# A change to a kernel

A Trainium2 kernel in Tile for eight cores. Each change is traced through the code before it is run; then its result is given, and at the end why.

## The inputs

From the reference program:

~~~python
kernel_name = 'mk_hybrid_d1_jaxref_r8_67dea5'
~~~

The reference program's inputs, by name, type and shape, before any split over the cores:

~~~text
L0_attn_a_x: bfloat16 [8, 512, 128]
L0_attn_a_Wi: bfloat16 [128, 512]
L0_attn_a_bi: bfloat16 [512]
L0_attn_a_Wx: bfloat16 [256, 384]
L0_attn_a_bx: bfloat16 [384]
L0_attn_a_Wdt: bfloat16 [64, 256]
L0_attn_a_bdt: bfloat16 [256]
L0_attn_a_A_log: bfloat16 [256, 64]
L0_attn_a_Dp: bfloat16 [256]
L0_attn_a_Wo: bfloat16 [256, 128]
L0_attn_a_bo: bfloat16 [128]
L0_attn_a_gamma: bfloat16 [128]
L0_attn_a_beta: bfloat16 [128]
L0_attn_b_Lambda_re: bfloat16 [64]
L0_attn_b_Lambda_im: bfloat16 [64]
L0_attn_b_B: bfloat16 [64, 128, 2]
L0_attn_b_C: bfloat16 [128, 64, 2]
L0_attn_b_D: bfloat16 [128]
L0_attn_b_log_step: bfloat16 [64, 1]
L0_ffn_Wg: bfloat16 [128, 8]
L0_ffn_W1: bfloat16 [8, 128, 256]
L0_ffn_W2: bfloat16 [8, 128, 256]
L0_ffn_W3: bfloat16 [8, 256, 128]
~~~

## The kernel

This version passes the check below.

~~~python
import math
import concourse.bass as bass
import concourse.tile as tile
from concourse import mybir
BF = mybir.dt.bfloat16
FP16 = mybir.dt.float16
F32 = mybir.dt.float32
I32 = mybir.dt.int32
ALU = mybir.AluOpType
ACT = mybir.ActivationFunctionType
L, D, DI, NS = 512, 128, 256, 64
NCH, CT = 4, 128
CHUNKS = ((0, 128), (128, 128), (256, 128), (384, 128))
SEG = 129
NAA = 4
UE = 16 * SEG
NE, HID = 8, 256
TWO_PI = 2.0 * math.pi
MAGIC = 12582912.0
def input_shard_spec():
    return {"L0_attn_a_x": (("core_a", "core_b", "hbm"), None, None)}
def kernel(tc, ins, outs):
    nc = tc.nc
    V, S, P, T, SY = nc.vector, nc.scalar, nc.gpsimd, nc.tensor, nc.sync
    g = {k[3:]: v for k, v in ins.items()}
    out = outs[0]
    from contextlib import ExitStack
    with ExitStack() as es, nc.allow_non_contiguous_dma(reason="small parameter loads"):
        cst = es.enter_context(tc.tile_pool(name="cst", bufs=1))
        big = es.enter_context(tc.tile_pool(name="big", bufs=2))
        dr = es.enter_context(tc.tile_pool(name="dr", bufs=1, space=bass.MemoryType.DRAM))
        psY = es.enter_context(tc.tile_pool(name="psY", bufs=2, space=bass.MemoryType.PSUM))
        psM = es.enter_context(tc.tile_pool(name="psM", bufs=6, space=bass.MemoryType.PSUM))
        def ct(shape, dt, name):
            return cst.tile(shape, dt, name=name)
        def mm_ps(shape=None, dt=F32):
            return psM.tile(shape or [128, 512], dt, name="psm")
        man = es.enter_context(tc.manual_schedule(engines={mybir.EngineType.Activation, mybir.EngineType.DVE,
                                                           mybir.EngineType.Pool, mybir.EngineType.PE, mybir.EngineType.SP}))
        x_sb = ct([128, NCH, D], BF, "x_sb")
        xr = g["attn_a_x"][0].rearrange("(c p) d -> p c d", p=128)
        wi = ct([128, 4 * 128], BF, "wi")
        wx = ct([128, 2, 384], BF, "wx")
        wdt = ct([64, DI], BF, "wdt")
        bi = ct([128, 4], BF, "bi")
        bx = ct([128, 3], BF, "bx")
        bxB = ct([64, 1], BF, "bxB")
        bdt = ct([128, 2], BF, "bdt")
        bdt2 = ct([128, 4], BF, "bdt2")
        dp = ct([128, 2], BF, "dp")
        alog = ct([128, 2, NS], BF, "alog")
        lp = ct([128, 3], BF, "lp")
        wo = ct([128, 2, D], BF, "wo")
        borow = ct([1, D], BF, "borow")
        gam = ct([128, D], BF, "gam")
        bet = ct([128, D], BF, "bet")
        dvec = ct([128, 1], BF, "dvec")
        w1 = ct([128, NE, HID], BF, "w1")
        w2 = ct([128, NE, HID], BF, "w2")
        w3 = ct([128, NE, 2, D], BF, "w3")
        wg = ct([128, NE], BF, "wg")
        bsb = ct([128, 2 * D], BF, "bsb")
        csb = ct([128, 2 * NS], BF, "csb")
        wof = ct([128, 2, D], F32, "wof")
        borf = ct([1, D], F32, "borf")
        onesf = ct([1, 128], F32, "onesf")
        def colvec(eng, t, src):
            eng.dma_start(out=t[:], in_=src[:].rearrange("(k p) -> p k", p=128))
        SY.dma_start(out=x_sb[:, 0:1, :], in_=xr[:, 0:1, :])
        S.dma_start(out=wi[:], in_=g["attn_a_Wi"][:, :])
        S.dma_start(out=wx[:], in_=g["attn_a_Wx"][:, :].rearrange("(k p) n -> p k n", p=128))
        colvec(SY, bi, g["attn_a_bi"])
        SY.dma_start(out=wdt[:], in_=g["attn_a_Wdt"][:, :])
        colvec(SY, bx, g["attn_a_bx"])
        colvec(SY, bdt, g["attn_a_bdt"])
        SY.dma_start(out=bxB[:], in_=g["attn_a_bx"][64:128].unsqueeze(1))
        for half in range(2):
            SY.dma_start(out=bdt2[64 * half:64 * half + 64, :], in_=g["attn_a_bdt"][:].rearrange("(b p) -> p b", p=64))
        SY.dma_start(out=x_sb[:, 1:4, :], in_=xr[:, 1:4, :])
        SY.dma_start(out=bet[:], in_=g["attn_a_beta"][:].unsqueeze(0).broadcast_to([128, D]))
        def tabs(name):
            S.preload_act_table_set(name)
        EXPT, SILU, SPLUS = "natural_log_exp_and_others", "silu_and_others", "softplus"
        ident = ct([128, 128], FP16, "ident")
        identf = ct([128, 128], F32, "identf")
        ones_f = ct([128, 128], BF, "ones_f")
        a_f = ct([128, 2, NS], F32, "a_f")
        DG0 = 32
        alog2 = ct([128, 4, NS], BF, "alog2")
        dgA = ct([128, 4, NS - DG0, 64], FP16, "dgA")
        dd = ct([128, 4, L], FP16, "dd")
        ident2 = ct([128, 64], FP16, "ident2")
        wdt2 = ct([64, 4, 2, 64], BF, "wdt2")
        V.memset(ones_f[:], 1.0)
        P.dma_start(out=alog[:], in_=g["attn_a_A_log"][:, :].rearrange("(h p) n -> p h n", p=128))
        P.affine_select(out=identf[:], in_=ones_f[:], pattern=[[-1, 128]], base=0, channel_multiplier=1,
                        compare_op=ALU.is_equal, fill=0.0)
        for half in range(2):
            P.dma_start(out=alog2[64 * half:64 * half + 64], in_=g["attn_a_A_log"][:, :].rearrange("(b p) n -> p b n", p=64))
        P.tensor_copy(out=ident[:], in_=identf[:])
        P.tensor_tensor(out=ident2[:], in0=ident[:, 0:64], in1=ident[:, 64:128], op=ALU.add)
        AAs = [ct([128, UE], F32, f"AA{i}") for i in range(NAA)]
        for a_ in AAs:
            P.memset(a_[:].rearrange("p (n t) -> p n t", t=SEG)[:, :, 0:1], 0.0)
        def sm(name, w=1):
            return ct([128, w], F32, "s5_" + name)
        lre, step, th, rho = sm("lre"), sm("step"), sm("th"), sm("rho")
        cs = sm("cs", 2)
        rrs = [sm("rr0"), sm("rr1")]
        xn = ct([128, NCH, D], F32, "xn")
        xb = ct([128, NCH, D], F32, "xb")
        delta = ct([128, 2, L], F32, "delta")
        u = ct([128, 2, L], F32, "u")
        g1 = ct([128, 2, L], F32, "g1")
        g2 = ct([128, 2, L], F32, "g2")
        bdram = dr.tile([NS, L], F32, name="bdram")
        outc = ct([128, NCH, D], BF, "outc")
        cy = ct([128, 2, NS], F32, "cy")
        xp = es.enter_context(tc.tile_pool(name="xp", bufs=3, reuse_waits="tile"))
        pro_es = ExitStack()
        pro = pro_es.enter_context(tc.tile_pool(name="pro", bufs=1))
        def pt(shape, dt, name):
            return pro.tile(shape, dt, name=name)
        mvs = pt([128, NCH, 2], F32, "mv")
        xnh = pt([128, L], FP16, "xnh")
        xnl = pt([128, L], FP16, "xnl")
        xs = pt([128, 2, L], F32, "xs")
        xsh = pt([128, 2, L], FP16, "xsh")
        xsl = pt([128, 2, L], FP16, "xsl")
        sres = pt([128, 2, L], F32, "sres")
        cf = pt([128, 2, L], F32, "cf")
        dB = pt([64, L], FP16, "dB")
        Bh = pt([64, CT], FP16, "Bh")
        Bl = pt([64, CT], FP16, "Bl")
        Bf = pt([64, L], F32, "Bf")
        eps = ct([128, 1], F32, "eps")
        V.memset(eps[:], 1e-5)
        def rstd(var, n):
            lv = xp.tile([128, n], F32, name=f"lv{n}")
            r = xp.tile([128, n], F32, name=f"rs{n}")
            S.activation(out=lv[:], in_=var, func=ACT.Ln, bias=eps[:])
            S.activation(out=r[:], in_=lv[:], func=ACT.Exp, scale=-0.5)
            return r
        def drain(*gs):
            for g_ in gs:
                for _ in g_:
                    pass
        def diag_build():
            a_2 = pt([128, 4, NS - DG0], F32, "a_2")
            a_hi = pt([128, 4, NS - DG0], FP16, "a_hi")
            a_s = pt([128, 4, NS - DG0], F32, "a_s")
            S.activation(out=a_2[:], in_=alog2[:, :, DG0:NS], func=ACT.Exp)
            yield
            P.tensor_scalar(out=a_2[:], in0=a_2[:], scalar1=-1.0, scalar2=-60000.0, op0=ALU.mult, op1=ALU.max)
            P.tensor_copy(out=a_hi[:], in_=a_2[:])
            P.tensor_copy(out=a_s[0:64], in_=a_hi[0:64])
            P.tensor_tensor(out=a_s[64:128], in0=a_2[64:128], in1=a_hi[64:128], op=ALU.subtract)
            yield
            W = 8
            for j in range(0, NS - DG0, W):
                for b in range(4):
                    P.tensor_tensor(out=dgA[:, b, j:j + W, :], in0=ident2[:].unsqueeze(1).broadcast_to([128, W, 64]),
                                    in1=a_s[:, b, j:j + W].unsqueeze(2).broadcast_to([128, W, 64]), op=ALU.mult)
                    if b % 2 == 1:
                        yield
        def p_inproj(blk, t0, n):
            ps = mm_ps([128, n])
            T.matmul(ps[:], wi[:, blk * 128:(blk + 1) * 128], xnh[:, t0:t0 + n], start=True, stop=False)
            T.matmul(ps[:], wi[:, blk * 128:(blk + 1) * 128], xnl[:, t0:t0 + n], start=False, stop=True)
            return ps
        def xdbl(lo, hi, t0, n):
            ps = mm_ps([128, n])
            i = 0
            for t_ in (xsh, xsl):
                for k in range(2):
                    T.matmul(ps[:hi - lo], wx[:, k, lo:hi], t_[:, k, t0:t0 + n], start=(i == 0), stop=(i == 3))
                    i += 1
            return ps
        def front(c0, n, extra_silu):
            t0, n_ = 128 * c0, 128 * n
            ts = slice(t0, t0 + n_)
            st = pt([128, n, 6], F32, f"st{c0}")
            for c in range(n):
                V.bn_stats(out=st[:, c, :], in_=x_sb[:, c0 + c, :])
            for c in range(n):
                V.bn_aggr(out=mvs[:, c0 + c, :], in_=st[:, c, :])
            r = rstd(mvs[:, c0:c0 + n, 1], n)
            if extra_silu:
                yield
                yield
            else:
                S.activation(out=a_f[:], in_=alog[:], func=ACT.Exp)
                tabs(SILU)
            psT = mm_ps([128, n_])
            for c in range(n):
                V.tensor_scalar(out=xn[:, c0 + c, :], in0=x_sb[:, c0 + c, :], scalar1=mvs[:, c0 + c, 0:1], scalar2=r[:, c:c + 1],
                                op0=ALU.subtract, op1=ALU.mult)
                T.transpose(psT[:, c * 128:(c + 1) * 128], xn[:, c0 + c, :], identf[:])
            yield
            if extra_silu:
                S.activation(out=xnh[:, ts], in_=psT[:], func=ACT.Copy)
                yield
            else:
                V.tensor_copy(out=xnh[:, ts], in_=psT[:])
            V.tensor_tensor(out=xnl[:, ts], in0=psT[:], in1=xnh[:, ts], op=ALU.subtract)
            pss = [p_inproj(blk, t0, n_) for blk in range(2)]
            if not extra_silu:
                V.tensor_copy(out=wdt2[:], in_=wdt[:].rearrange("p (b m) -> p b m", b=4).unsqueeze(2).broadcast_to([64, 4, 2, 64]))
            yield
            if extra_silu:
                tabs(SILU)
            for blk in range(2):
                S.activation(out=xs[:, blk, ts], in_=pss[blk][:], func=ACT.Silu, bias=bi[:, blk:blk + 1])
            if extra_silu:
                for blk in range(2):
                    ps = p_inproj(2 + blk, 0, L)
                    S.activation(out=sres[:, blk, :], in_=ps[:], func=ACT.Silu, bias=bi[:, 2 + blk:3 + blk])
                for j in range(2):
                    S.activation(out=cs[:, j:j + 1], in_=rrs[j][:], func=ACT.Sin)
                tabs(EXPT)
            else:
                tabs(SPLUS)
            yield
            for blk in range(2):
                V.tensor_copy(out=xsh[:, blk, ts], in_=xs[:, blk, ts])
            for blk in range(2):
                V.tensor_tensor(out=xsl[:, blk, ts], in0=xs[:, blk, ts], in1=xsh[:, blk, ts], op=ALU.subtract)
            psd = xdbl(0, 64, t0, n_)
            psb = xdbl(64, 128, t0, n_)
            yield
            V.tensor_scalar(out=dB[:, ts], in0=psd[0:64, :], scalar1=bx[0:64, 0:1], scalar2=None, op0=ALU.add)
            S.activation(out=Bf[:, ts], in_=psb[0:64, :], func=ACT.Identity, bias=bxB[:])
            if not extra_silu:
                V.tensor_copy(out=Bh[:], in_=Bf[:, ts])
                V.tensor_tensor(out=Bl[:], in0=Bf[:, ts], in1=Bh[:], op=ALU.subtract)
            SY.dma_start(out=bdram[:, ts], in_=Bf[:, ts])
            psx = []
            for h in range(2):
                ps = mm_ps([128, n_])
                T.matmul(ps[:], wdt[:, h * 128:(h + 1) * 128], dB[:, ts], start=True, stop=True)
                psx.append(ps)
            if extra_silu:
                tabs(SPLUS)
            for h in range(2):
                S.activation(out=delta[:, h, ts], in_=psx[h][:], func=ACT.Softplus, bias=bdt[:, h:h + 1])
            for b in range(4):
                ps = mm_ps([128, n_])
                T.matmul(ps[:], wdt2[:, b].rearrange("p r m -> p (r m)"), dB[:, ts], start=True, stop=True)
                S.activation(out=dd[:, b, ts], in_=ps[:], func=ACT.Softplus, bias=bdt2[:, b:b + 1])
            tabs(EXPT)
            yield
            if extra_silu:
                yield
            for h in range(2):
                V.tensor_tensor(out=u[:, h, ts], in0=delta[:, h, ts], in1=xs[:, h, ts], op=ALU.mult)
        def late_loads():
            colvec(SY, dp, g["attn_a_Dp"])
            for half in range(2):
                ps_ = slice(64 * half, 64 * half + 64)
                SY.dma_start(out=lp[ps_, 0:1], in_=g["attn_b_Lambda_re"][:].unsqueeze(1))
                SY.dma_start(out=lp[ps_, 1:2], in_=g["attn_b_Lambda_im"][:].unsqueeze(1))
                SY.dma_start(out=lp[ps_, 2:3], in_=g["attn_b_log_step"][:, :])
            SY.dma_start(out=gam[:], in_=g["attn_a_gamma"][:].unsqueeze(0).broadcast_to([128, D]))
            SY.dma_start(out=dvec[:], in_=g["attn_b_D"][:].unsqueeze(1))
            SY.dma_start(out=borow[:], in_=g["attn_a_bo"][:].unsqueeze(0))
            SY.dma_start(out=wo[:], in_=g["attn_a_Wo"][:, :].rearrange("(k p) n -> p k n", p=128))
            for half in range(2):
                ps_ = slice(64 * half, 64 * half + 64)
                SY.dma_start(out=bsb[ps_, :], in_=g["attn_b_B"][:, :, :].rearrange("p h r -> p (h r)"))
            SY.dma_start(out=csb[:], in_=g["attn_b_C"][:, :, :].rearrange("h p r -> h (p r)"))
            SY.dma_start(out=wg[:], in_=g["ffn_Wg"][:, :])
        def w_loads():
            SY.dma_start(out=w1[:], in_=g["ffn_W1"][:, :, :].rearrange("e c h -> c e h"))
            SY.dma_start(out=w2[:], in_=g["ffn_W2"][:, :, :].rearrange("e c h -> c e h"))
            SY.dma_start(out=w3[:], in_=g["ffn_W3"][:, :, :].rearrange("e (b p) c -> p e b c", p=128))
        def angles():
            P.tensor_scalar(out=lre[:], in0=lp[:, 0:1], scalar1=-1e-4, scalar2=None, op0=ALU.min)
            S.activation(out=step[:], in_=lp[:, 2:3], func=ACT.Exp)
            yield
            S.activation(out=rho[:], in_=lre[:], func=ACT.Exp, scale=step[:])
            P.tensor_tensor(out=th[:], in0=lp[:, 1:2], in1=step[:], op=ALU.mult)
            for j, off in ((0, 0.25), (1, 0.0)):
                kk, rr = sm(f"kk{j}"), rrs[j]
                P.tensor_scalar(out=kk[:], in0=th[:], scalar1=1.0 / TWO_PI, scalar2=off, op0=ALU.mult, op1=ALU.add)
                P.tensor_scalar(out=kk[:], in0=kk[:], scalar1=MAGIC, scalar2=None, op0=ALU.add)
                P.tensor_scalar(out=kk[:], in0=kk[:], scalar1=-MAGIC, scalar2=None, op0=ALU.add)
                P.tensor_scalar(out=rr[:], in0=th[:], scalar1=off * TWO_PI, scalar2=None, op0=ALU.add)
                P.tensor_scalar(out=kk[:], in0=kk[:], scalar1=-TWO_PI, scalar2=None, op0=ALU.mult)
                P.tensor_tensor(out=rr[:], in0=rr[:], in1=kk[:], op=ALU.add)
                P.tensor_scalar(out=rr[:], in0=rr[:], scalar1=3.1415925, scalar2=-3.1415925, op0=ALU.min, op1=ALU.max)
        def late_prologue():
            for h in range(2):
                ps = xdbl(128 + 128 * h, 256 + 128 * h, 0, L)
                yield
                S.activation(out=cf[:, h, :], in_=ps[:], func=ACT.Identity, bias=bx[:, 1 + h:2 + h])
            yield
            for h in range(2):
                P.tensor_tensor(out=g1[:, h, :], in0=cf[:, h, :], in1=sres[:, h, :], op=ALU.mult)
                yield
            for h in range(2):
                V.scalar_tensor_tensor(out=g2[:, h, :], in0=xs[:, h, :], scalar=dp[:, h:h + 1], in1=sres[:, h, :],
                                       op0=ALU.mult, op1=ALU.mult)
                yield
            P.tensor_tensor(out=xb[:], in0=x_sb[:], in1=bet[:].unsqueeze(1).broadcast_to([128, NCH, D]), op=ALU.add)
            P.tensor_copy(out=wof[:], in_=wo[:])
            P.tensor_copy(out=borf[:], in_=borow[:])
            P.memset(onesf[:], 1.0)
        ubs, hhs, bosd, ypd, X = {}, {}, {}, {}, {}
        units = []
        for ci, (t0, n_) in enumerate(CHUNKS):
            nq = UE // (n_ + 1)
            for q in range(NS // nq):
                for h in range(2):
                    units.append((ci, t0, n_, nq, q * nq, h))
        NU = len(units)
        first_of = {}
        for i, x_ in enumerate(units):
            first_of.setdefault(x_[0], i)
        def v3(t, n_):
            return t[:].rearrange("p (n t) -> p n t", t=SEG)
        def bos_load(qi):
            ci, t0, n_, nq, n0, h = units[qi]
            t = big.tile([128, nq, n_], F32, name="bos")
            SY.dma_start(out=t[:], in_=bdram[n0:n0 + nq, t0:t0 + n_].unsqueeze(0).broadcast_to([128, nq, n_]))
            bosd[ci, n0] = t
        def halfrange(s):
            qi, p = s // 2, s % 2
            nq = units[qi][3]
            return qi, p, range(p * nq // 2, (p + 1) * nq // 2)
        def exps(s):
            if s >= 2 * NU:
                return
            qi, p, jr = halfrange(s)
            ci, t0, n_, nq, n0, h = units[qi]
            AA = AAs[qi % NAA]
            if n0 >= (DG0 if ci == 0 else 48) and s != 15:
                for j in range(jr[0], jr[-1] + 1, 4):
                    pe = mm_ps([128, 4, CT])
                    for m in range(4):
                        for s2 in range(2):
                            T.matmul(pe[64 * s2:64 * s2 + 64, m, :], dgA[:, 2 * h + s2, n0 - DG0 + j + m, :], dd[:, 2 * h + s2, t0:t0 + n_],
                                     start=True, stop=True)
                    S.activation(out=v3(AA, n_)[:, j:j + 4, 1:SEG], in_=pe[:], func=ACT.Exp)
                return
            for j in jr:
                S.activation(out=v3(AA, n_)[:, j, 1:SEG], in_=delta[:, h, t0:t0 + n_], func=ACT.Exp, scale=a_f[:, h, n0 + j:n0 + j + 1])
        bps = []
        def bcast_first():
            for j in range(4):
                ps = mm_ps([128, 4, 128])
                for m in range(4):
                    n = 4 * j + m
                    T.matmul(ps[:, m, :], ident[0:64, n:n + 1].broadcast_to([64, 128]), Bh[:], start=True, stop=False)
                    T.matmul(ps[:, m, :], ident[0:64, n:n + 1].broadcast_to([64, 128]), Bl[:], start=False, stop=True)
                bps.append(ps)
        def ubm(s):
            if s >= 2 * NU:
                return
            qi, p, jr = halfrange(s)
            ci, t0, n_, nq, n0, h = units[qi]
            if p == 0:
                ubs[qi] = big.tile([128, UE], F32, name="ub")
            ub = ubs[qi]
            uu = u[:, h, t0:t0 + n_].unsqueeze(1)
            a, b = jr[0], jr[-1] + 1
            if qi < 2:
                for j in range(2 * p, 2 * p + 2):
                    V.tensor_tensor(out=v3(ub, n_)[:, 4 * j:4 * j + 4, 1:SEG], in0=bps[j][:], in1=uu.broadcast_to([128, 4, n_]), op=ALU.mult)
            else:
                (V if qi < 3 else P).tensor_tensor(out=v3(ub, n_)[:, a:b, 1:SEG], in0=bosd[ci, n0][:, a:b, :], in1=uu.broadcast_to([128, b - a, n_]), op=ALU.mult)
            if p == 0:
                if ci > 0:
                    P.tensor_copy(out=v3(ub, n_)[:, :, 0], in_=cy[:, h, n0:n0 + nq])
                else:
                    (V if qi < 4 else P).memset(v3(ub, n_)[:, :, 0:1], 0.0)
        def scan(s, part=0, parts=1):
            qi, p, jr = halfrange(s)
            ci, t0, n_, nq, n0, h = units[qi]
            if p == 0 and part == 0:
                hhs[qi] = big.tile([128, UE], F32, name="hh")
            hh = hhs[qi]
            w = UE // 2 // parts
            sl = slice(p * UE // 2 + part * w, p * UE // 2 + (part + 1) * w)
            V.tensor_tensor_scan(out=hh[:, sl], data0=AAs[qi % NAA][:, sl], data1=ubs[qi][:, sl], initial=0.0, op0=ALU.mult, op1=ALU.add)
        def ymm(s, part=0, parts=1):
            if s < 0:
                return
            qi, p, jr = halfrange(s)
            ci, t0, n_, nq, n0, h = units[qi]
            hh = hhs[qi]
            a, b = jr[0], jr[-1] + 1
            k_ = len(jr) // parts
            jr = jr[part * k_:(part + 1) * k_]
            first = first_of[ci] == qi and p == 0 and part == 0
            last = p == 1 and (qi + 1 == NU or units[qi + 1][0] != ci)
            if first:
                yp = psY.tile([128, 2, 128], F32, name="yp")
                for k in range(n_ // 128):
                    ypd[t0 // 128 + k] = (yp, 128 * k)
            ypt = ypd[t0 // 128][0]
            if ci < NCH - 1 and p == 1 and part == parts - 1:
                P.tensor_copy(out=cy[:, h, n0:n0 + nq], in_=v3(hh, n_)[:, :, n_])
            for n in jr:
                T.matmul(ypt[:, h, 0:n_], identf[:], v3(hh, n_)[:, n, 1:SEG], start=(first and n == 0), stop=(last and n == nq - 1))
        def s5_consts(G):
            COS = ct([128, L], F32, "COS")
            SIN = ct([128, L], F32, "SIN")
            dgD = ct([128, 128], F32, "dgD")
            rho_t = ct([128, CT], F32, "rho_t")
            bbT = ct([128, 2, 128], F32, "bbT")
            ccT = ct([128, 2, 128], F32, "ccT")
            X["s5"] = (COS, SIN, bbT, ccT, dgD, rho_t)
            G.memset(COS[:, 0:1], 1.0)
            G.memset(SIN[:, 0:1], 0.0)
            cc = ct([128, 10, 2], F32, "s5_cc")
            G.tensor_copy(out=cc[:, 0, :], in_=cs[:])
            tq = ct([128, 2, 256], F32, "s5t")
            t3 = ct([128, 2], F32, "s5s")
            n_ = 1
            for k in range(9):
                ck, sk = cc[:, k, 0:1], cc[:, k, 1:2]
                S.activation(out=tq[:, 0, :n_], in_=SIN[:, :n_], func=ACT.Copy, scale=sk)
                S.activation(out=tq[:, 1, :n_], in_=COS[:, :n_], func=ACT.Copy, scale=sk)
                V.tensor_tensor(out=t3[:], in0=cc[:, k, :], in1=sk.broadcast_to([128, 2]), op=ALU.mult)
                yield
                V.scalar_tensor_tensor(out=COS[:, n_:2 * n_], in0=COS[:, :n_], scalar=ck, in1=tq[:, 0, :n_], op0=ALU.mult, op1=ALU.subtract)
                V.scalar_tensor_tensor(out=SIN[:, n_:2 * n_], in0=SIN[:, :n_], scalar=ck, in1=tq[:, 1, :n_], op0=ALU.mult, op1=ALU.add)
                V.scalar_tensor_tensor(out=cc[:, k + 1, 0:1], in0=ck, scalar=ck, in1=t3[:, 1:2], op0=ALU.mult, op1=ALU.subtract)
                V.tensor_tensor(out=cc[:, k + 1, 1:2], in0=t3[:, 0:1], in1=t3[:, 0:1], op=ALU.add)
                n_ *= 2
                yield
            fre, fim, nr, ni, den, t_ = sm("fre"), sm("fim"), sm("nr"), sm("ni"), sm("den"), sm("t_")
            lim = sm("lim")
            G.tensor_copy(out=lim[:], in_=lp[:, 1:2])
            G.tensor_tensor(out=nr[:], in0=cs[:, 0:1], in1=rho[:], op=ALU.mult)
            G.tensor_scalar(out=nr[:], in0=nr[:], scalar1=-1.0, scalar2=None, op0=ALU.add)
            G.tensor_tensor(out=ni[:], in0=cs[:, 1:2], in1=rho[:], op=ALU.mult)
            G.tensor_tensor(out=den[:], in0=lre[:], in1=lre[:], op=ALU.mult)
            G.tensor_tensor(out=t_[:], in0=lim[:], in1=lim[:], op=ALU.mult)
            G.tensor_tensor(out=den[:], in0=den[:], in1=t_[:], op=ALU.add)
            yield
            V.reciprocal(out=den[:], in_=den[:])
            yield
            t2 = sm("t2")
            G.tensor_tensor(out=t_[:], in0=ni[:], in1=lim[:], op=ALU.mult)
            G.tensor_tensor(out=t2[:], in0=nr[:], in1=lre[:], op=ALU.mult)
            G.tensor_tensor(out=fre[:], in0=t2[:], in1=t_[:], op=ALU.add)
            G.tensor_tensor(out=fre[:], in0=fre[:], in1=den[:], op=ALU.mult)
            G.tensor_tensor(out=t_[:], in0=nr[:], in1=lim[:], op=ALU.mult)
            G.tensor_tensor(out=t2[:], in0=ni[:], in1=lre[:], op=ALU.mult)
            G.tensor_tensor(out=fim[:], in0=t2[:], in1=t_[:], op=ALU.subtract)
            G.tensor_tensor(out=fim[:], in0=fim[:], in1=den[:], op=ALU.mult)
            co = ct([128, 4], F32, "s5_co")
            for ps_, cols in ((slice(0, 64), (fre, (fim, -1.0), fim, fre)), (slice(64, 128), (fim, fre, (fre, -1.0), fim))):
                for j, it in enumerate(cols):
                    if isinstance(it, tuple):
                        G.tensor_scalar(out=co[ps_, j:j + 1], in0=it[0][ps_, :], scalar1=it[1], scalar2=None, op0=ALU.mult)
                    else:
                        G.tensor_copy(out=co[ps_, j:j + 1], in_=it[ps_, :])
            yield
            b3 = bsb[:].rearrange("p (h r) -> p h r", r=2)
            psbb = mm_ps([128, 2, 128])
            bbs = []
            for j in range(2):
                t1 = ct([128, D], F32, f"s5b{j}")
                bb = ct([128, D], F32, f"s5bb{j}")
                V.tensor_scalar(out=t1[:], in0=b3[:, :, 0], scalar1=co[:, 2 * j:2 * j + 1], scalar2=None, op0=ALU.mult)
                V.scalar_tensor_tensor(out=bb[:], in0=b3[:, :, 1], scalar=co[:, 2 * j + 1:2 * j + 2], in1=t1[:], op0=ALU.mult, op1=ALU.add)
                T.transpose(psbb[:, j, :], bb[:], identf[:])
            yield
            yield
            V.tensor_copy(out=bbT[:], in_=psbb[:])
            c3 = csb[:].rearrange("h (p r) -> h p r", r=2)
            c2 = ct([128, 2, 2, NS], F32, "c2")
            G.tensor_copy(out=c2[:, 0, 0, :], in_=c3[:, :, 0])
            G.tensor_scalar(out=c2[:, 0, 1, :], in0=c3[:, :, 1], scalar1=-1.0, scalar2=None, op0=ALU.mult)
            G.tensor_copy(out=c2[:, 1, 0, :], in_=c2[:, 0, 1, :])
            G.tensor_scalar(out=c2[:, 1, 1, :], in0=c3[:, :, 0], scalar1=-1.0, scalar2=None, op0=ALU.mult)
            pscc = mm_ps([128, 2, 128])
            for j in range(2):
                T.transpose(pscc[:, j, :], c2[:, j].rearrange("p a n -> p (a n)"), identf[:])
            V.tensor_scalar(out=dgD[:], in0=identf[:], scalar1=dvec[:], scalar2=None, op0=ALU.mult)
            P.tensor_copy(out=rho_t[:], in_=rho[:].broadcast_to([128, CT]))
            yield
            yield
            V.tensor_copy(out=ccT[:], in_=pscc[:])
        def chain(cs_, E, late=False):
            nc_ = len(cs_)
            R = range(nc_)
            def wt(shape, dt, name):
                return [wk.tile(shape, dt, name=f"{name}{i}") for i in R]
            def xt(shape, dt, name):
                return [xp.tile(shape, dt, name=f"{name}{i}") for i in R]
            def stats(ts_):
                mv = xp.tile([128, nc_, 2], F32, name=f"mv_{nc_}")
                st = wk.tile([128, nc_, 6], F32, name=f"st_{nc_}")
                for i in R:
                    V.bn_stats(out=st[:, i, :], in_=ts_[i][:])
                for i in R:
                    V.bn_aggr(out=mv[:, i, :], in_=st[:, i, :])
                return mv
            def norm(ts_, mv, r, name):
                o = wt([128, D], F32, name)
                for i in R:
                    V.tensor_scalar(out=o[i][:], in0=ts_[i][:], scalar1=mv[:, i, 0:1], scalar2=r[:, i:i + 1], op0=ALU.subtract, op1=ALU.mult)
                return o
            def tsl(i):
                return slice(cs_[i] * CT, (cs_[i] + 1) * CT)
            y1 = wt([128, 2, CT], F32, "y1")
            for i in R:
                yp, off = ypd[cs_[i]]
                V.tensor_tensor(out=y1[i][:], in0=yp[:, :, off:off + 128], in1=g1[:, :, tsl(i)], op=ALU.mult)
            yield
            for i in R:
                E.tensor_tensor(out=y1[i][:], in0=y1[i][:], in1=g2[:, :, tsl(i)], op=ALU.add)
            pz = [mm_ps([128, D]) for i in R]
            for i in R:
                T.matmul(pz[i][:], onesf[:], borf[:], start=True, stop=False)
                for h in range(2):
                    T.matmul(pz[i][:], y1[i][:, h, :], wof[:, h, :], start=False, stop=(h == 1))
            yield
            yield
            z = xt([128, D], F32, "z")
            for i in R:
                V.tensor_tensor(out=z[i][:], in0=pz[i][:], in1=xn[:, cs_[i], :], op=ALU.add)
            mv = stats(z)
            yield
            r = rstd(mv[:, :, 1], nc_)
            if E is P:
                yield
            zn = norm(z, mv, r, "zn")
            yield
            x1 = xt([128, D], F32, "x1")
            for i in R:
                E.tensor_tensor(out=zn[i][:], in0=zn[i][:], in1=gam[:], op=ALU.mult)
                E.tensor_tensor(out=x1[i][:], in0=zn[i][:], in1=xb[:, cs_[i], :], op=ALU.add)
            yield
            X[cs_[0], 1] = x1
            mv = stats(x1)
            yield
            def ffn(xin, mv, k):
                r = rstd(mv[:, :, 1], nc_)
                tail = E is V
                if tail:
                    tabs(SILU)
                if E is P:
                    yield
                xf = norm(xin, mv, r, "xf")
                pst = [mm_ps([128, 128]) for i in R]
                for i in R:
                    T.transpose(pst[i][:], xf[i][:], identf[:])
                yield
                xh, xl = xt([128, 128], FP16, "xh"), xt([128, 128], FP16, "xl")
                for i in R:
                    V.tensor_copy(out=xh[i][:], in_=pst[i][:])
                    V.tensor_tensor(out=xl[i][:], in0=pst[i][:], in1=xh[i][:], op=ALU.subtract)
                psl = mm_ps([128, 2, NE])
                for i in R:
                    T.matmul(psl[:, i, :], xh[i][:], wg[:], start=(i == 0), stop=False)
                    T.matmul(psl[:, i, :], xl[i][:], wg[:], start=False, stop=(i == nc_ - 1))
                yield
                m8, lgm = xt([128, 8], F32, "m8"), xt([128, NE], F32, "lgm")
                th_, em, hd, wv = wt([128, NE], F32, "th"), xt([128, NE], F32, "em"), xt([128, 1], F32, "hd"), xt([128, NE], F32, "wv")
                V.max(out=m8[0][:], in_=psl[:, 0, :])
                V.tensor_scalar(out=lgm[0][:], in0=psl[:, 0, :], scalar1=m8[0][:, 0:1], scalar2=None, op0=ALU.subtract)
                V.tensor_scalar(out=hd[0][:], in0=m8[0][:, 0:1], scalar1=m8[0][:, 1:2], scalar2=0.5, op0=ALU.subtract, op1=ALU.mult)
                V.tensor_scalar(out=em[0][:], in0=psl[:, 0, :], scalar1=m8[0][:, 1:2], scalar2=0.5, op0=ALU.is_ge, op1=ALU.mult)
                def gate():
                    S.activation(out=th_[0][:], in_=lgm[0][:], func=ACT.Tanh, bias=hd[0][:])
                def weights():
                    V.scalar_tensor_tensor(out=wv[0][:], in0=th_[0][:], scalar=1.0, in1=em[0][:], op0=ALU.add, op1=ALU.mult)
                def mmj(w_, j):
                    pg = mm_ps()
                    for m in range(4):
                        e, b = 2 * j + m // 2, m % 2
                        T.matmul(pg[:, m * 128:(m + 1) * 128], w_[:, e, b * 128:(b + 1) * 128], xh[0][:], start=True, stop=(k == 3))
                        if k == 1:
                            T.matmul(pg[:, m * 128:(m + 1) * 128], w_[:, e, b * 128:(b + 1) * 128], xl[0][:], start=False, stop=True)
                    return pg
                if not tail:
                    hs_ = [mmj(w1, j) for j in range(4)]
                hid = wt([128, NE, 2, 128], FP16, "hid")
                se = wt([128, NE, D], FP16, "se")
                pso = {}
                i = 0
                def silu(j, psh):
                    if late and k == 3:
                        if j == 0:
                            X["shl"] = big.tile([128, 16, CT], F32, name="bos")
                        t = X["shl"][:, 4 * j:4 * j + 4, :].rearrange("p a t -> p (a t)")
                    else:
                        t = w1p.tile([128, 512], F32, name=f"sh{j}")[:]
                    S.activation(out=t, in_=psh[:], func=ACT.Silu)
                    return t
                def fin(j, t, psg):
                    V.tensor_tensor(out=hid[0][:, 2 * j:2 * j + 2].rearrange("p e b t -> p (e b t)"), in0=psg[:], in1=t, op=ALU.mult)
                def w3pair(j):
                    pe_ = mm_ps([128, 2, D])
                    for m in range(2):
                        for b in range(2):
                            T.matmul(pe_[:, m, :], hid[0][:, 2 * j + m, b, :], w3[:, 2 * j + m, b, :], start=(b == 0), stop=(b == 1))
                    return pe_
                def wspair(j, pe_):
                    t = se[0][:, 2 * j:2 * j + 2, :]
                    if j % 2 == 1:
                        V.tensor_tensor(out=t, in0=pe_[:], in1=wv[0][:, 2 * j:2 * j + 2].unsqueeze(2).broadcast_to([128, 2, D]), op=ALU.mult)
                    else:
                        for m in range(2):
                            S.activation(out=t[:, m, :], in_=pe_[:, m, :], func=ACT.Copy, scale=wv[0][:, 2 * j + m:2 * j + m + 1])
                def accpair(j):
                    if j == 0:
                        pso[0] = mm_ps([128, D])
                    for m in range(2):
                        T.matmul(pso[0][:], ident[:], se[0][:, 2 * j + m, :], start=(j == 0 and m == 0), stop=(j == 3 and m == 1))
                def w3mm(j):
                    pe_ = mm_ps([128, 4, D])
                    for m in range(4):
                        for b in range(2):
                            T.matmul(pe_[:, m, :], hid[0][:, 4 * j + m, b, :], w3[:, 4 * j + m, b, :], start=(b == 0), stop=(b == 1))
                    return pe_
                def wscale(j, pe_):
                    for m in range(4):
                        e = 4 * j + m
                        S.activation(out=se[0][:, e, :], in_=pe_[:, m, :], func=ACT.Copy, scale=wv[0][:, e:e + 1])
                def accmm(j):
                    if j == 0:
                        pso[0] = mm_ps([128, D])
                    for m in range(4):
                        e = 4 * j + m
                        T.matmul(pso[0][:], ident[:], se[0][:, e, :], start=(e == 0), stop=(e == NE - 1))
                if tail:
                    h0, g0 = mmj(w1, 0), mmj(w2, 0)
                    t0_ = silu(0, h0)
                    h1, g1_ = mmj(w1, 1), mmj(w2, 1)
                    t1_ = silu(1, h1)
                    gate()
                    fin(0, t0_, g0)
                    h2, g2_ = mmj(w1, 2), mmj(w2, 2)
                    t2_ = silu(2, h2)
                    fin(1, t1_, g1_)
                    weights()
                    h3, g3_ = mmj(w1, 3), mmj(w2, 3)
                    t3_ = silu(3, h3)
                    p0 = w3pair(0)
                    wspair(0, p0)
                    p1 = w3pair(1)
                    fin(2, t2_, g2_)
                    fin(3, t3_, g3_)
                    wspair(1, p1)
                    p2 = w3pair(2)
                    wspair(2, p2)
                    p3 = w3pair(3)
                    wspair(3, p3)
                    for j in range(4):
                        accpair(j)
                    if k == 1:
                        tabs(EXPT)
                else:
                    yield
                    inside = late and k == 3
                    if not inside:
                        tabs(SILU)
                    gate()
                    ts_ = [silu(j, hs_[j]) for j in range(4)]
                    if not inside:
                        tabs(EXPT)
                    if late and k == 3:
                        yield
                        gs = [mmj(w2, j) for j in range(2)]
                        yield
                        weights()
                        fin(0, ts_[0], gs[0])
                        gs.append(mmj(w2, 2))
                        yield
                        fin(1, ts_[1], gs[1])
                        gs.append(mmj(w2, 3))
                        pa = w3mm(0)
                        yield
                        fin(2, ts_[2], gs[2])
                        yield
                        fin(3, ts_[3], gs[3])
                        pb = w3mm(1)
                        yield
                        wscale(0, pa)
                        yield
                        V.tensor_tensor(out=se[0][:, 4:8, :], in0=pb[:], in1=wv[0][:, 4:8].unsqueeze(2).broadcast_to([128, 4, D]), op=ALU.mult)
                        yield
                        accmm(0)
                        accmm(1)
                        yield
                        V.tensor_tensor(out=outc[:, cs_[0], :], in0=pso[0][:], in1=xin[0][:], op=ALU.add)
                        return
                    gs = [mmj(w2, j) for j in range(2)]
                    yield
                    yield
                    weights()
                    for j in range(2):
                        fin(j, ts_[j], gs[j])
                    gs += [mmj(w2, j) for j in range(2, 4)]
                    pa = w3mm(0)
                    yield
                    for j in range(2, 4):
                        fin(j, ts_[j], gs[j])
                    wscale(0, pa)
                    pb = w3mm(1)
                    accmm(0)
                    yield
                    wscale(1, pb)
                    accmm(1)
                yield
                for i in R:
                    c = cs_[i]
                    if k == 1:
                        X[c, 2] = xp.tile([128, D], F32, name=f"x2{i}")
                        V.tensor_tensor(out=X[c, 2][:], in0=pso[i][:], in1=xin[i][:], op=ALU.add)
                    else:
                        V.tensor_tensor(out=outc[:, c, :], in0=pso[i][:], in1=xin[i][:], op=ALU.add)
            yield from ffn(x1, mv, 1)
            x2 = [X[c, 2] for c in cs_]
            mv = stats(x2)
            yield
            COS, SIN, bbT, ccT, dgD, rho_t = X["s5"]
            r = rstd(mv[:, :, 1], nc_)
            if E is P:
                yield
            un = norm(x2, mv, r, "un")
            pst = [mm_ps([128, 128]) for i in R]
            for i in R:
                T.transpose(pst[i][:], un[i][:], identf[:])
            yield
            unT = wt([128, 128], F32, "unT")
            for i in R:
                if E is P:
                    S.activation(out=unT[i][:], in_=pst[i][:], func=ACT.Copy)
                else:
                    V.tensor_copy(out=unT[i][:], in_=pst[i][:])
            psv = [mm_ps([128, 2, CT]) for i in R]
            for i in R:
                for j in range(2):
                    T.matmul(psv[i][:, j, :], bbT[:, j, :], unT[i][:], start=True, stop=True)
            yield
            v1, v2 = wt([128, CT], F32, "v1"), wt([128, CT], F32, "v2")
            for i in R:
                V.tensor_tensor(out=v1[i][:], in0=psv[i][:, 0, :], in1=COS[:, tsl(i)], op=ALU.mult)
                V.tensor_tensor(out=v2[i][:], in0=psv[i][:, 1, :], in1=SIN[:, tsl(i)], op=ALU.mult)
            yield
            for i in R:
                E.tensor_tensor(out=v1[i][:], in0=v1[i][:], in1=v2[i][:], op=ALU.add)
            yield
            zc = wt([128, 2, CT], F32, "zc")
            for i in R:
                zz = xp.tile([128, CT], F32, name="zz")
                V.tensor_tensor_scan(out=zz[:], data0=rho_t[:], data1=v1[i][:],
                                     initial=(0.0 if cs_[i] == 0 else X["zz"][:, CT - 1:CT]), op0=ALU.mult, op1=ALU.add)
                X["zz"] = zz
                P.tensor_tensor(out=zc[i][:, 0, :], in0=zz[:], in1=COS[:, tsl(i)], op=ALU.mult)
                E.tensor_tensor(out=zc[i][:, 1, :], in0=zz[:], in1=SIN[:, tsl(i)], op=ALU.mult)
            psy = [mm_ps([128, D]) for i in R]
            for i in R:
                T.matmul(psy[i][:], unT[i][:], dgD[:], start=True, stop=False)
                for j in range(2):
                    T.matmul(psy[i][:], zc[i][:, j, :], ccT[:, j, :], start=False, stop=(j == 1))
            yield
            yield
            x3 = xt([128, D], F32, "x3")
            for i in R:
                V.tensor_tensor(out=x3[i][:], in0=psy[i][:], in1=x2[i][:], op=ALU.add)
            mv = stats(x3)
            yield
            yield from ffn(x3, mv, 3)
        gens = []
        def advance(newest=False):
            for g_ in list(gens[-1:] if newest else gens):
                try:
                    next(g_)
                except StopIteration:
                    gens.remove(g_)
        tabs(EXPT)
        drain(front(0, 1, False))
        drain(diag_build())
        V.tensor_scalar(out=a_f[:], in0=a_f[:], scalar1=-1.0, scalar2=-60000.0, op0=ALU.mult, op1=ALU.max)
        bcast_first()
        bos_load(2)
        ubm(0)
        exps(0)
        late_loads()
        ubm(1)
        exps(1)
        bos_load(4)
        w_loads()
        def second():
            yield from front(1, 3, True)
            yield from late_prologue()
        starts = {1: [second], 4: [angles], 10: [lambda: s5_consts(P)], 17: [lambda: chain([0], P)], 33: [lambda: chain([1], P)], 49: [lambda: chain([2], P, True)]}
        for s_ in range(2 * NU):
            if s_ == 15:
                pro_es.close()
                w1p = es.enter_context(tc.tile_pool(name="w1p", bufs=1, reuse_waits="tile"))
                wk = es.enter_context(tc.tile_pool(name="wk", bufs=2, reuse_waits="tile"))
            for mk in starts.get(s_, []):
                gens.append(mk())
            advance()
            if s_ == 0:
                for k_ in range(2, 4):
                    exps(k_)
            exps(s_ + 4)
            if s_ + 2 >= 6:
                ubm(s_ + 2)
            if s_ < 48:
                scan(s_)
                if s_ < 4:
                    ubm(s_ + 2)
            else:
                scan(s_, 0, 2)
                ymm(s_ - 1, 1, 2)
                if 48 < s_ < 63:
                    advance(True)
                scan(s_, 1, 2)
                ymm(s_, 0, 2)
            if s_ < 48:
                ymm(s_ - 1)
                if s_ == 47:
                    ymm(47, 0, 2)
            if s_ % 4 == 2 and s_ >= 6 and s_ // 2 + 3 < NU:
                bos_load(s_ // 2 + 3)
        ymm(2 * NU - 1, 1, 2)
        ca, cb = gens
        c3 = chain([3], V)
        def run(order):
            for ch in order.split():
                if ch[0] == "W":
                    ps = mm_ps()
                    for _ in range(int(ch[1:])):
                        T.matmul(ps[:], wi[:, 0:128], wi[:], start=True, stop=True)
                    continue
                g_ = {"A": ca, "B": cb, "C": c3}[ch[0]]
                for _ in range(int(ch[1:] or 1)):
                    next(g_, None)
        run("A2 C2 A C2 B C3 A C B A W1 C W1")
        every = ct([128, 8, 2, D], BF, "every")
        every2 = ct([128, 8, D], BF, "every2")
        every3 = ct([128, 8, D], BF, "every3")
        with tc.collective(replica_groups=[list(range(8))], shared_outs=[every[:], every2[:], every3[:]], sems=3) as ccx:
            r0, r1, r2 = ccx.sems
            ccx.remote_dma_broadcast_einops(every[:].rearrange("p r c d -> p r (c d)"), outc[:, 0:2, :].rearrange("p c d -> p (c d)"),
                                            remote_sem=r0, repeat="R p f -> S p R f")
            run("C C B W2 C B C B2 C C C2 B B W4 C B C B C B")
            ccx.remote_dma_broadcast_einops(every2[:], outc[:, 2, :], remote_sem=r1, repeat="R p f -> S p R f")
            drain(c3)
            ccx.remote_dma_broadcast_einops(every3[:], outc[:, 3, :], remote_sem=r2, repeat="R p f -> S p R f")
            ccx.wait_inc(r0, 16, acquire=[every[:]])
            ccx.wait_inc(r1, 16, acquire=[every2[:]])
            ccx.wait_inc(r2, 16, acquire=[every3[:]])
        for r in range(8):
            SY.dma_start(out=out[r].rearrange("(c p) d -> p c d", p=128)[:, 0:2, :], in_=every[:, r])
        for r in range(2):
            SY.dma_start(out=out[4 * r:4 * r + 4, 256:384, :].rearrange("r p d -> p r d"), in_=every2[:, 4 * r:4 * r + 4, :])
        for r in range(2):
            S.dma_start(out=out[4 * r:4 * r + 4, 384:512, :].rearrange("r p d -> p r d"), in_=every3[:, 4 * r:4 * r + 4, :])
~~~

## The check

Each version is built for the chip and then run in the instruction-level simulator with its race detector on. The run must end, and the outputs must be finite and agree with the reference within bounds. A version can fail by a data race, a semaphore race, a deadlock, NaN or inf, wrong values, a read of memory that it has not written, or a refusal by the build. The simulator fills memory that was never written with NaN and refuses most reads of bytes that still belong to an earlier tile. Tile gives a tile its slot at its first write; tiles of one tag take their slots in the order in which the code first writes them, while other ready work may be reordered; a deadlock over slots is found when the kernel is built.

## Change 1, to the kernel above

~~~diff
--- before.py
+++ after.py
@@ -791,7 +791,7 @@
         def second():
             yield from front(1, 3, True)
             yield from late_prologue()
-        starts = {1: [second], 4: [angles], 10: [lambda: s5_consts(P)], 17: [lambda: chain([0], P)], 33: [lambda: chain([1], P)], 49: [lambda: chain([2], P, True)]}
+        starts = {1: [second], 4: [angles], 10: [lambda: s5_consts(P)], 17: [lambda: chain([0], P)], 34: [lambda: chain([1], P)], 49: [lambda: chain([2], P, True)]}
         for s_ in range(2 * NU):
             if s_ == 15:
                 pro_es.close()
~~~

### Trace

1. The diff has one hunk, in `starts`: key `33: [lambda: chain([1], P)]` becomes `34`. No shape, tag, semaphore or index is edited. It shifts when chain 1's generator is created and advanced, and so the interleaving of tags in `xp`, `wk`, `w1p`, `psm` and the reads of `yp`.

2. Is chunk 1's `yp` still held correctly? With 8 units per chunk, chunk 1 covers s=16..31 and `ymm(31)` is issued at s_=32. `yp` is read at s_=34. `psY` has two buffers; chunk 3 first writes `yp` at `ymm(48, 0, 2)`, s_=48. The read at 34 precedes it, so this closes.

3. Does the `w1p` tag `sh{j}` (bufs=1) now deadlock? Chain 0's k=3 silus are its 31st next, s_=47. Chain 1's k=1 silus are its 13th, now s_=46 (was 45), and its `fin` calls are nexts 15 and 16, now s_=48 and 49. ACT therefore waits at s_=47 for DVE multiplies at 48 and 49. On DVE before the last of them stand `scan(47)`, chain 1's `weights`, both parts of `scan(48)` and chain 0's `weights`, `fin(0)`, `fin(1)`. The scans use exponentials issued four trips earlier; chain 0's `fin(0)` and `fin(1)` need only silus 0 and 1, released by chain 1's `fin(0)`, `fin(1)` at s_=48.

4. PSUM in the same stretch: at s_=46 four `hs_` tiles of chain 0 and two `gs` of chain 1 fill six `psm` slots. Chain 0's `gs` waits for slots that chain 1's `fin(0)` and the following silus release. At s_=48, chain 1's `gs[2]`, `gs[3]` fit, and `pa` can wait until s_=49, when DVE releases more. The matmuls feeding those `fin` calls precede `pa` on PE, so no cycle forms here.

5. Does chain 1 still finish? Yields for E=P, late False, counted through the body: y1 1; pz 2, 3; stats 4; rstd 5; zn 6; x1 7; stats 8. In `ffn` k=1: 9 rstd, 10 transpose, 11 psl, 12 before the gate, 13 and 14 after `gs`, 15 after `pa`, 16 after `accmm(0)`, 17 before the result. Then 18 stats, 19 rstd, 20 transpose, 21 psv, 22 v1, 23 add, 24 and 25 after psy, 26 stats. In `ffn` k=3: 27 to 35 in the same pattern. The line `V.tensor_tensor(out=outc[:, c, :], ...)` runs only in the 36th next.

6. Advances in the loop: `advance()` runs once per s_. From 33 to 63 that was 31 nexts; from 34 to 63 it is 30. `advance(True)` takes `gens[-1:]`, which is chain 2 from s_=49 on, so it gives chain 1 nothing. Chain 0 takes its 36th next at s_=52 and is removed, so `ca, cb = gens` still unpacks chains 1 and 2.

7. The tail: `run("A2 C2 A C2 B C3 A C B A W1 C W1")` gives A 2+1+1+1 = 5. Formerly 31+5 = 36, exactly the result write. Now 30+5 = 35, stopping at the yield just before it. The second `run` string contains only B, C and W; `drain(c3)` drains chain 3 alone. No later line advances `ca`, so `outc[:, 1, :]` is never written.

8. Who reads those bytes? `ccx.remote_dma_broadcast_einops(..., outc[:, 0:2, :]...)` sends columns 0 and 1 into `every`, then `out[r]...[:, 0:2, :]` is stored from `every[:, r]`. `outc` is a `cst` tile, bufs=1, in a pool that stays open: its column 1 has no writer and no printed earlier tile. Column 0 comes from chain 0, so the tile has its slot. By the check's text the unwritten bytes hold NaN, and a plain copy carries them into rows 128..255 of each block of `out`.

9. Late table order: chain 1's k=3 silus move into `A2`, bracketed by `tabs(SILU)` and `tabs(EXPT)` before chain 3's first rstd. The Trainium skill's ScalarE page says a function missing from the active set gives garbage without fault, and that this is normally prevented by a pass that puts a load before every activation that needs one.

10. Weighing: the missing write of `outc[:, 1, :]` holds on every schedule, and no printed line prevents it. Slot cycles did not appear where checked. The forecast is NaN in the output; the root is a read of never-written bytes, so G is the near alternative.

Verdict before the run: it produces NaN or inf (chance of passing: 2 in 100).

### Result

The version read memory that it had not written, or went out of bounds.

~~~text
concourse.bass_interp.WorkerFailure: Worker process crashed during simulation: 2 (exit code 1), 3 (exit code 1), 5 (exit code 1), 8 (exit code 1)
Worker 2 raised RuntimeError: Attempt to read data for sbuf tensor outc_186 (id: 58) accessed memory that's partially uninitialized
(The other workers' errors are in this exception's `raised`, and on stderr.)
~~~

## Trying a fix

Steps 5 to 7 found this fault, and step 8 the read: in the cut message worker 2 finds `outc_186` partially uninitialized, the `outc[:, 0:2, :]` that the first broadcast sends. Chain 1 gets 30 + 5 nexts of 36. The repair supplies the missing one as `A3`, before chain 3 starts, and keeps key 34.

~~~diff
--- before.py
+++ after.py
@@ -837,5 +837,5 @@
                 for _ in range(int(ch[1:] or 1)):
                     next(g_, None)
-        run("A2 C2 A C2 B C3 A C B A W1 C W1")
+        run("A3 C2 A C2 B C3 A C B A W1 C W1")
         every = ct([128, 8, 2, D], BF, "every")
         every2 = ct([128, 8, D], BF, "every2")
~~~

Chain 1 now gets 30 + 6 = 36 nexts, so `outc[:, 1, :]` is written before the broadcast. `A3` runs nexts 31 to 33, after which the tail matches the passing version. The new order puts chain 2's `psl` before chain 1's last `gs`: four `hs_`, that `psl` and one `gs` fill six `psm` slots, and the second `gs` waits only for a silu already possible. The table loads still bracket the silus. A hidden slot or value fault seems unlikely. Chance of passing: 92 in 100.

The patched version passed the check.

The run confirms that one more `A` lets chain 1 finish: 30 + 6 = 36. The patch cures the fault and keeps key 34; it was not run on a chip. The forecast's "chain 2's `psl` before chain 1's last `gs`" is false as news: `gs[2]` and `gs[3]` already followed it; only the first two now do as well. Elsewhere nothing needs mending, but chain 2 also has no slack: 29 + 2 + 9 = 40 calls, the store in the 40th.

## Why change 1 failed

The deciding rule is the check's own: bytes never written may as a rule not be read. Before the change the exact sum of 31 + 5 protected the store, with none to spare; `next(g_, None)` never reports a chain left unfinished.

A chip would be harmed, by the code: chunk 1's result is not stored and leftover bytes go out as rows 128 to 255 of every block. Not run on a chip.

The trace in hindsight. The cause was right, the predicted symptom was not. Steps 5 to 7 decided it, and their counts hold. Step 8 is false for the simulated run in "a plain copy carries them into rows 128..255": the simulator refused the read of `outc` itself. Step 10 is false for the same reason in "The forecast is NaN in the output"; it ranked the refused read second, though the check names a read of unwritten memory as a failure. The build got through, so the slot cycles looked for in steps 3 and 4 were not found by it. The failing run left the table order of step 9 open; the patched version, with chain 1's silus in `A3`, still before chain 3 starts, passed with right values, which agrees with it.

To carry over. When the start trip of a hand-advanced generator moves, recount its `next` calls, loop plus tail string, against its yields plus one, and see whether its last store is still emitted before the buffer is read.
